# A change to a kernel

A Trainium2 kernel in raw Bass. Each change is traced through the code before it is run; then its result is given, and at the end why.

## The inputs

From the reference program:

~~~python
kernel_name = 'mk_dlrm_tower_d1_rec_r8_0fd68d'
~~~

The reference program's inputs, by name, type and shape:

~~~text
dense_ctx: float32 [512, 16]
ids: int32 [512, 32]
tbl_0: float32 [1000, 64]
tbl_1: float32 [1000, 64]
tbl_2: float32 [1000, 64]
tbl_3: float32 [12500, 64]
tbl_4: float32 [125000, 64]
tbl_5: float32 [12500, 64]
tbl_6: float32 [12500, 64]
tbl_7: float32 [1250, 64]
tbl_8: float32 [12500, 64]
tbl_9: float32 [12500, 64]
tbl_10: float32 [12500, 64]
tbl_11: float32 [12500, 64]
tbl_12: float32 [12500, 64]
tbl_13: float32 [12500, 64]
tbl_14: float32 [125000, 64]
tbl_15: float32 [1000, 64]
tbl_16: float32 [1000, 64]
tbl_17: float32 [12500, 64]
tbl_18: float32 [1250, 64]
tbl_19: float32 [12500, 64]
tbl_20: float32 [1250, 64]
tbl_21: float32 [12500, 64]
tbl_22: float32 [12500, 64]
tbl_23: float32 [1250, 64]
tbl_24: float32 [12500, 64]
tbl_25: float32 [1000, 64]
tbl_26: float32 [1000, 64]
tbl_27: float32 [1000, 64]
tbl_28: float32 [1000, 64]
tbl_29: float32 [1000, 64]
tbl_30: float32 [12500, 64]
tbl_31: float32 [12500, 64]
W_top1: float32 [512, 512]
b_top1: float32 [512]
W_top2: float32 [512, 256]
b_top2: float32 [256]
W_top3: float32 [256, 1]
L0_rec_kernel: float32 [64, 496, 64]
~~~

## The kernel

This version passes the check below.

~~~python
import concourse.bass as bass
from concourse import mybir
from contextlib import ExitStack
F32 = mybir.dt.float32
F32R = mybir.dt.float32r
I32 = mybir.dt.int32
MULT = mybir.AluOpType.mult
ADD = mybir.AluOpType.add
SUB = mybir.AluOpType.subtract
IS_EQUAL = mybir.AluOpType.is_equal
NOT_EQUAL = mybir.AluOpType.not_equal
COPY = mybir.ActivationFunctionType.Copy
RELU = mybir.ActivationFunctionType.Relu
P = 128
FEATURES, EMB, BATCH = 32, 64, 512
BTILES = BATCH // P
COUPLES = FEATURES // 2
TABLE_ROWS = (1000, 1000, 1000, 12500, 125000, 12500, 12500, 1250, 12500, 12500, 12500, 12500, 12500, 12500,
              125000, 1000, 1000, 12500, 1250, 12500, 1250, 12500, 12500, 1250, 12500, 1000, 1000, 1000, 1000,
              1000, 12500, 12500)
HOT = 6
HOT_ROWS = 1000
HOT_CHUNKS = 8
HOT_PARTS = HOT_ROWS // HOT_CHUNKS
HOT_COUPLES = HOT // 2
ORDER = [n for n in range(FEATURES) if TABLE_ROWS[n] == HOT_ROWS][:HOT]
ORDER += [n for n in range(FEATURES) if n not in ORDER]
TILES = [(j, m) for j in range(1, FEATURES) for m in range((j + 1) // 2)]
NTILES = len(TILES)
ROUND = 4
ROUNDS = NTILES // ROUND
CHUNK = 16
CHUNKS = NTILES // CHUNK
CHUNK_ROUNDS = CHUNK // ROUND
BLOCK_ROUNDS = P // (2 * ROUND)
BLOCKS = ROUNDS // BLOCK_ROUNDS
STRIP = 32
PAIRS = FEATURES * (FEATURES - 1) // 2
DENSE = 16
H1, H2 = 512, 256
H1T, H2T = H1 // P, H2 // P
X_SLOTS = 3
M_SLOTS = 3
HOT_SLOTS = 4
K_SLOTS = 3
PROD_SLOTS = 4
BIL_SLOTS = 3
def first_tile(couple):
    return couple * couple
def couple_round(couple):
    if couple == 0:
        return 0
    start, end = first_tile(couple - 1), first_tile(couple)
    return min(end // ROUND, max(-(-start // ROUND) + 1, (end - 12) // ROUND))
def chunk_round(q):
    return max(0, CHUNK_ROUNDS * q - 5)
def high_round(q):
    return max(q > 1, chunk_round(q) - 3)
def z_row(tile, second):
    r = tile // ROUND
    return r // BLOCK_ROUNDS, STRIP * (tile % ROUND) + 2 * (r % BLOCK_ROUNDS) + second
def build(nc, ids, ids_hot, tables, kpairs, dense_rows, w1, b1, w2, b2, w3, out):
    couples_at, chunks_at, high_at = {}, {}, {}
    for k in range(COUPLES):
        couples_at.setdefault(couple_round(k), []).append(k)
    for q in range(CHUNKS):
        chunks_at.setdefault(chunk_round(q), []).append(q)
        high_at.setdefault(high_round(q), []).append(q)
    ctx = ExitStack()
    with ctx:
        def sb(name, shape, dt=F32):
            return ctx.enter_context(nc.sbuf_tensor(name, shape, dt))
        def sem(name):
            return ctx.enter_context(nc.semaphore(name))
        ids_sb = sb("ids_sb", [P, BTILES, FEATURES], I32)
        x_rows = sb("x_rows", [P, X_SLOTS, BTILES, 2 * EMB])
        hot_row = sb("hot_row", [P, HOT_CHUNKS])
        hot_table = sb("hot_table", [P, 2, HOT_CHUNKS, 2, EMB], F32R)
        one_hot = sb("one_hot", [P, HOT_SLOTS, BATCH], F32R)
        ident = sb("ident", [P, P])
        x_t = sb("x_t", [P, COUPLES, BATCH])
        x_split = sb("x_split", [P, 2, 2, BATCH], F32R)
        moving = sb("moving", [P, M_SLOTS, 2, 2, BATCH], F32R)
        k_raw = sb("k_raw", [P, 2, CHUNK // 2 * P])
        k_split = sb("k_split", [P, 2, 2, CHUNK // 2 * P], F32R)
        k_st = sb("k_st", [P, K_SLOTS, CHUNK, P], F32R)
        prod = sb("prod", [P, PROD_SLOTS, 2, BATCH])
        pick = sb("pick", [P, 2 * STRIP - 2])
        late = sb("late", [P, 3, BLOCKS, BATCH])
        z_t = late[:, 0, :, :]
        dense_sb = late[:, 1, :, :]
        w1_sb = late[:, 2, :, :]
        b1_sb = sb("b1_sb", [P, H1T])
        w2_sb = sb("w2_sb", [P, H1T, H2])
        b2_sb = sb("b2_sb", [P, H2T])
        w3_sb = sb("w3_sb", [P, H2T])
        y_sb = sb("y_sb", [1, BATCH])
        early = late[:, :, :, :].rearrange("p a b n -> p (a b) n")
        hot_ids = early[:, 0:HOT, :].bitcast(I32)
        hot_raw = early[:, HOT:2 * HOT, :].rearrange("p f (c e) -> p f c e", e=EMB)
        h2_t = prod[:, 0, :, :]
        h1_t = prod[:, 1:3, :, :].rearrange("p a b n -> p (a b) n")
        bil = ctx.enter_context(nc.psum_tensor("bil", [P, BIL_SLOTS, 2, BATCH], F32))
        z_ps = ctx.enter_context(nc.psum_tensor("z_ps", [P, BATCH], F32))
        t_ps = ctx.enter_context(nc.psum_tensor("t_ps", [P, BATCH], F32))
        ids_in = sem("ids_in")
        weights_in = sem("weights_in")
        zeroed = sem("zeroed")
        pick_zeroed = sem("pick_zeroed")
        ident_ready = sem("ident_ready")
        pick_ready = sem("pick_ready")
        gathered = [sem(f"gathered{i}") for i in range(X_SLOTS)]
        rows_numbered = sem("rows_numbered")
        hot_in = [sem(f"hot_in{f}") for f in range(HOT)]
        hot_high = sem("hot_high")
        hot_low = sem("hot_low")
        hot_made = sem("hot_made")
        hot_used = sem("hot_used")
        hot_added = sem("hot_added")
        transposed = sem("transposed")
        x_high = sem("x_high")
        x_ready = sem("x_ready")
        x_low = sem("x_low")
        moving_ready = sem("moving_ready")
        k_in = [sem(f"k_in{i}") for i in range(2)]
        k_high = sem("k_high")
        k_low = sem("k_low")
        k_placed = [sem(f"k_placed{i}") for i in range(K_SLOTS)]
        bil_done = sem("bil_done")
        prod_done = sem("prod_done")
        summed = sem("summed")
        z_copied = sem("z_copied")
        h1_sum = sem("h1_sum")
        h1_ready = sem("h1_ready")
        h2_sum = sem("h2_sum")
        h2_ready = sem("h2_ready")
        y_sum = sem("y_sum")
        y_ready = sem("y_ready")
        y_out = sem("y_out")
        block = ctx.enter_context(nc.Block())
        @block.gpsimd
        def _(pool):
            pool.wait_ge(zeroed, 1)
            nc.gpsimd.affine_select(out=ident[:, :], in_=ident[:, :], compare_op=NOT_EQUAL, fill=1.0,
                                    base=0, pattern=[[-1, P]], channel_multiplier=1).then_inc(ident_ready, 1)
            nc.gpsimd.iota(hot_row[0:HOT_PARTS, :], pattern=[[1, HOT_CHUNKS]], base=0,
                           channel_multiplier=HOT_CHUNKS,
                           allow_small_or_imprecise_dtypes=True).then_inc(rows_numbered, 1)
            pool.wait_ge(ids_in, 16)
            for k in range(HOT_COUPLES, COUPLES):
                n = k - HOT_COUPLES
                if n >= X_SLOTS:
                    pool.wait_ge(transposed, n - X_SLOTS + 1)
                for half in range(2):
                    for c in range(BTILES):
                        nc.gpsimd.indirect_dma_start(
                            x_rows[:, n % X_SLOTS, c, half * EMB:(half + 1) * EMB], None, tables[2 * k + half],
                            bass.IndirectOffsetOnAxis(ap=ids_sb[:, c, 2 * k + half:2 * k + half + 1], axis=0),
                        ).then_inc(gathered[n % X_SLOTS], 16)
        @block.sync
        def _(sp):
            sp.dma_start(ids_sb[:, :, :], ids).then_inc(ids_in, 16)
            def load_hot(f):
                sp.dma_start(hot_ids[0:HOT_PARTS, f, :],
                             ids_hot[f:f + 1, :].broadcast_to([HOT_PARTS, BATCH])).then_inc(hot_in[f], 16)
                sp.dma_start(hot_raw[0:HOT_PARTS, f, :, :],
                             tables[f].rearrange("(p c) e -> p c e", c=HOT_CHUNKS)).then_inc(hot_in[f], 16)
            load_hot(0)
            sp.dma_start(k_raw[:, 0, :], kpairs[0, :, :]).then_inc(k_in[0], 16)
            load_hot(1)
            load_hot(2)
            sp.dma_start(k_raw[:, 1, :], kpairs[1, :, :]).then_inc(k_in[1], 16)
            for f in range(3, HOT):
                load_hot(f)
            half = CHUNK // 2
            for q in range(CHUNKS):
                if q == K_SLOTS:
                    sp.wait_ge(hot_low, HOT)
                    sp.wait_ge(hot_made, HOT_CHUNKS * HOT)
                    for dst, src in ((dense_sb, dense_rows), (w1_sb, w1), (b1_sb[:, :], b1),
                                     (w2_sb[:, :, :], w2), (b2_sb[:, :], b2), (w3_sb[:, :], w3)):
                        sp.dma_start(dst, src).then_inc(weights_in, 16)
                sp.wait_ge(k_high, q + 1)
                sp.wait_ge(k_low, q + 1)
                if q + 2 < CHUNKS:
                    sp.dma_start(k_raw[:, q % 2, :], kpairs[q + 2, :, :]).then_inc(k_in[q % 2], 16)
                if q >= K_SLOTS:
                    sp.wait_ge(bil_done, (q - K_SLOTS + 1) * CHUNK // 2)
                for tiles in range(2):
                    for part in range(2):
                        sp.dma_start(
                            k_st[part * EMB:(part + 1) * EMB, q % K_SLOTS, tiles * half:(tiles + 1) * half, :].bitcast(F32),
                            k_split[tiles * EMB:(tiles + 1) * EMB, q % 2, part, :].bitcast(F32).rearrange(
                                "p (t n) -> p t n", t=half),
                        ).then_inc(k_placed[q % K_SLOTS], 16)
            sp.wait_ge(y_ready, 1)
            sp.dma_start(out, y_sb[:, :]).then_inc(y_out, 16)
            sp.wait_ge(y_out, 16)
        @block.scalar
        def _(act):
            def split_k(q):
                act.wait_ge(k_in[q % 2], 16 * (q // 2 + 1))
                if q >= 2:
                    act.wait_ge(k_placed[(q - 2) % K_SLOTS], 64 * ((q - 2) // K_SLOTS + 1))
                nc.scalar.activation(k_split[:, q % 2, 0, :], k_raw[:, q % 2, :], COPY).then_inc(k_high, 1)
            def split_table(f):
                act.wait_ge(hot_in[f], 32)
                if f >= 2:
                    act.wait_ge(hot_used, HOT_CHUNKS * (f - 1))
                nc.scalar.activation(hot_table[0:HOT_PARTS, f % 2, :, 0, :], hot_raw[0:HOT_PARTS, f, :, :],
                                     COPY).then_inc(hot_high, 1)
            def wait_for_slot(k):
                if k >= M_SLOTS:
                    act.wait_ge(bil_done, (first_tile(k - M_SLOTS + 1) - 1) // 2 + 1)
                    if k - M_SLOTS < HOT_COUPLES:
                        act.wait_ge(hot_added, 2 * (k - M_SLOTS + 1))
            def prepare_hot(f):
                act.wait_ge(hot_used, HOT_CHUNKS * (f + 1))
                wait_for_slot(f // 2)
                for part in range(2):
                    for copy in range(2):
                        last = nc.scalar.activation(
                            moving[copy * EMB:(copy + 1) * EMB, f // 2 % M_SLOTS, f % 2, part, :],
                            (t_ps, z_ps)[f % 2][part * EMB:(part + 1) * EMB, :], COPY)
                last.then_inc(moving_ready, 1)
            def prepare_x(k):
                n = k - HOT_COUPLES
                act.wait_ge(transposed, n + 1)
                s = n % 2
                if n >= 2:
                    act.wait_ge(x_low, n - 1)
                nc.scalar.activation(x_split[:, s, 0, :], t_ps[:, :], COPY).then_inc(x_high, 1)
                wait_for_slot(k)
                for feature in range(2):
                    rows = slice(feature * EMB, (feature + 1) * EMB)
                    for part in range(2):
                        if part == 0:
                            act.wait_ge(x_high, n + 1)
                        else:
                            act.wait_ge(x_low, n + 1)
                        for copy in range(2):
                            last = nc.scalar.activation(
                                moving[copy * EMB:(copy + 1) * EMB, k % M_SLOTS, feature, part, :],
                                x_split[rows, s, part, :].bitcast(F32), COPY)
                    last.then_inc(moving_ready, 1)
                    if feature == 0:
                        nc.scalar.activation(x_t[:, k, :], t_ps[:, :], COPY).then_inc(x_ready, 1)
            split_table(0)
            split_table(1)
            for r in range(ROUNDS):
                for q in high_at.get(r, []):
                    split_k(q)
                for k in couples_at.get(r, []):
                    if k >= HOT_COUPLES:
                        prepare_x(k)
                        continue
                    for f in (2 * k, 2 * k + 1):
                        if f + 2 < HOT:
                            split_table(f + 2)
                        prepare_hot(f)
            act.wait_ge(weights_in, 16 * 6)
            for n in range(H1T):
                act.wait_ge(h1_sum, n + 1)
                nc.scalar.activation(h1_t[:, n, :], bil[:, n // 2, n % 2, :], RELU,
                                     bias=b1_sb[:, n:n + 1]).then_inc(h1_ready, 1)
            for n in range(H2T):
                act.wait_ge(h2_sum, n + 1)
                nc.scalar.activation(h2_t[:, n, :], bil[:, 2, n, :], RELU, bias=b2_sb[:, n:n + 1]).then_inc(h2_ready, 1)
            act.wait_ge(y_sum, 1)
            nc.scalar.activation(y_sb[:, :], t_ps[0:1, :], COPY).then_inc(y_ready, 1)
        @block.vector
        def _(dve):
            nc.vector.memset(ident[:, :], 0.0).then_inc(zeroed, 1)
            nc.vector.memset(pick[:, :], 0.0).then_inc(pick_zeroed, 1)
            dve.wait_ge(pick_zeroed, 1)
            nc.vector.memset(pick[0:EMB, STRIP - 2:STRIP - 1], 1.0)
            nc.vector.memset(pick[EMB:P, STRIP - 1:STRIP], 1.0).then_inc(pick_ready, 1)
            def split_k(q):
                dve.wait_ge(k_high, q + 1)
                nc.vector.tensor_tensor(k_split[:, q % 2, 1, :], k_raw[:, q % 2, :],
                                        k_split[:, q % 2, 0, :].bitcast(F32), SUB).then_inc(k_low, 1)
            def make_hot(f, add):
                dve.wait_ge(hot_high, f + 1)
                nc.vector.tensor_tensor(hot_table[0:HOT_PARTS, f % 2, :, 1, :], hot_raw[0:HOT_PARTS, f, :, :],
                                        hot_table[0:HOT_PARTS, f % 2, :, 0, :].bitcast(F32), SUB).then_inc(hot_low, 1)
                if f == 0:
                    dve.wait_ge(rows_numbered, 1)
                for c in range(HOT_CHUNKS):
                    if c == HOT_SLOTS and add:
                        add_hot(f - 1)
                    made = f * HOT_CHUNKS + c
                    if made >= HOT_SLOTS:
                        dve.wait_ge(hot_used, made - HOT_SLOTS + 1)
                    nc.vector.tensor_scalar(one_hot[0:HOT_PARTS, made % HOT_SLOTS, :], hot_ids[0:HOT_PARTS, f, :],
                                            hot_row[0:HOT_PARTS, c:c + 1], None, IS_EQUAL).then_inc(hot_made, 1)
            def add_hot(f):
                rows = slice(f % 2 * EMB, f % 2 * EMB + EMB)
                dve.wait_ge(moving_ready, f + 1)
                nc.vector.tensor_tensor(x_t[rows, f // 2, :], moving[EMB:P, f // 2 % M_SLOTS, f % 2, 0, :].bitcast(F32),
                                        moving[EMB:P, f // 2 % M_SLOTS, f % 2, 1, :].bitcast(F32),
                                        ADD).then_inc(hot_added, 1)
            def split_x(k):
                n = k - HOT_COUPLES
                s = n % 2
                dve.wait_ge(x_high, n + 1)
                if n >= 2:
                    dve.wait_ge(moving_ready, HOT + 2 * (n - 1))
                nc.vector.tensor_tensor(x_split[:, s, 1, :], t_ps[:, :],
                                        x_split[:, s, 0, :].bitcast(F32), SUB).then_inc(x_low, 1)
            starts = {first_tile(m + 1) - 1 for m in range(COUPLES)}
            def multiply(g):
                dve.wait_ge(bil_done, g + 1)
                if g >= PROD_SLOTS:
                    dve.wait_ge(summed, (g - PROD_SLOTS) // 2 + 1)
                if 2 * g in starts or 2 * g + 1 in starts:
                    m = max(TILES[2 * g][1], TILES[2 * g + 1][1])
                    if m < HOT_COUPLES:
                        dve.wait_ge(hot_added, 2 * m + 2)
                    else:
                        dve.wait_ge(x_ready, m - HOT_COUPLES + 1)
                ma, mb = TILES[2 * g][1], TILES[2 * g + 1][1]
                if mb == ma + 1:
                    nc.vector.tensor_tensor(prod[:, g % PROD_SLOTS, :, :], bil[:, g % BIL_SLOTS, :, :],
                                            x_t[:, ma:ma + 2, :], MULT).then_inc(prod_done, 1)
                else:
                    nc.vector.tensor_tensor(prod[:, g % PROD_SLOTS, 0, :], bil[:, g % BIL_SLOTS, 0, :],
                                            x_t[:, ma, :], MULT)
                    nc.vector.tensor_tensor(prod[:, g % PROD_SLOTS, 1, :], bil[:, g % BIL_SLOTS, 1, :],
                                            x_t[:, mb, :], MULT).then_inc(prod_done, 1)
            def finish_block(g):
                dve.wait_ge(summed, BLOCK_ROUNDS * (g + 1))
                if g == 0:
                    dve.wait_ge(weights_in, 16 * 6)
                nc.vector.tensor_tensor(z_t[:, g, :], z_ps[:, :], dense_sb[:, g, :], ADD).then_inc(z_copied, 1)
            for r in range(ROUNDS):
                for q in chunks_at.get(r, []):
                    split_k(q)
                early = [k for k in couples_at.get(r, []) if first_tile(k) // ROUND <= r]
                for k in early:
                    if k >= HOT_COUPLES:
                        split_x(k)
                hot = [f for k in couples_at.get(r, []) if k < HOT_COUPLES for f in (2 * k, 2 * k + 1)]
                for n, f in enumerate(hot):
                    make_hot(f, n > 0)
                if hot:
                    add_hot(hot[-1])
                multiply(2 * r)
                if r % BLOCK_ROUNDS == 1 and r > 1:
                    finish_block(r // BLOCK_ROUNDS - 1)
                for k in couples_at.get(r, []):
                    if k not in early and k >= HOT_COUPLES:
                        split_x(k)
                multiply(2 * r + 1)
            finish_block(BLOCKS - 1)
        @block.tensor
        def _(pe):
            def look_up(f):
                pe.wait_ge(hot_low, f + 1)
                if f >= 2:
                    pe.wait_ge(moving_ready, f - 1)
                for c in range(HOT_CHUNKS):
                    made = f * HOT_CHUNKS + c
                    pe.wait_ge(hot_made, made + 1)
                    nc.tensor.matmul(
                        (t_ps, z_ps)[f % 2][:, :], hot_table[0:HOT_PARTS, f % 2, c, :, :].rearrange("p a e -> p (a e)"),
                        one_hot[0:HOT_PARTS, made % HOT_SLOTS, :], start=(c == 0), stop=(c == HOT_CHUNKS - 1),
                    ).then_inc(hot_used, 1)
            def transpose(k):
                n = k - HOT_COUPLES
                slot = n % X_SLOTS
                pe.wait_ge(gathered[slot], 16 * 2 * BTILES * (n // X_SLOTS + 1))
                if n == 0:
                    pe.wait_ge(moving_ready, HOT)
                else:
                    pe.wait_ge(x_ready, n)
                    pe.wait_ge(x_low, n)
                for c in range(BTILES):
                    last = nc.tensor.transpose(t_ps[:, c * P:(c + 1) * P], x_rows[:, slot, c, :], ident[:, :])
                last.then_inc(transposed, 1)
            def contract(g):
                if g >= BIL_SLOTS:
                    pe.wait_ge(prod_done, g - BIL_SLOTS + 1)
                for t in range(2):
                    tile = 2 * g + t
                    j = TILES[tile][0]
                    for part in range(2):
                        last = nc.tensor.matmul(
                            bil[:, g % BIL_SLOTS, t, :], k_st[:, tile // CHUNK % K_SLOTS, tile % CHUNK, :],
                            moving[:, j // 2 % M_SLOTS, j % 2, part, :], start=(part == 0), stop=(part == 1))
                last.then_inc(bil_done, 1)
            def sum_round(r):
                g, s = r // BLOCK_ROUNDS, r % BLOCK_ROUNDS
                pe.wait_ge(prod_done, 2 * r + 2)
                if r == 0:
                    pe.wait_ge(moving_ready, HOT)
                if s == 0 and g >= 1:
                    pe.wait_ge(z_copied, g)
                for c in range(ROUND):
                    last = nc.tensor.matmul(
                        z_ps[c * STRIP:(c + 1) * STRIP, :],
                        pick[:, STRIP - 2 - 2 * s:2 * STRIP - 2 - 2 * s],
                        prod[:, (2 * r + c // 2) % PROD_SLOTS, c % 2, :],
                        start=(s == 0), stop=(s == BLOCK_ROUNDS - 1), tile_position=(0, c * STRIP))
                last.then_inc(summed, 1)
            pe.wait_ge(ident_ready, 1)
            pe.wait_ge(pick_ready, 1)
            ready = 0
            for r in range(ROUNDS):
                for k in couples_at.get(r, []):
                    if k < HOT_COUPLES:
                        look_up(2 * k)
                        look_up(2 * k + 1)
                    else:
                        transpose(k)
                if r % CHUNK_ROUNDS == 0:
                    q = r // CHUNK_ROUNDS
                    pe.wait_ge(k_placed[q % K_SLOTS], 64 * (q // K_SLOTS + 1))
                for g in (2 * r, 2 * r + 1):
                    need = max(TILES[2 * g][0], TILES[2 * g + 1][0]) + 1
                    if need > ready:
                        pe.wait_ge(moving_ready, need)
                        ready = need
                    contract(g)
                if r >= 1:
                    sum_round(r - 1)
            sum_round(ROUNDS - 1)
            pe.wait_ge(weights_in, 16 * 6)
            pe.wait_ge(z_copied, BLOCKS - 1)
            for n in range(H1T):
                cols = slice(n * P, (n + 1) * P)
                for g in range(BLOCKS - 1):
                    nc.tensor.matmul(bil[:, n // 2, n % 2, :], w1_sb[:, g, cols], z_t[:, g, :],
                                     start=(g == 0), stop=False)
            pe.wait_ge(z_copied, BLOCKS)
            for n in range(H1T):
                nc.tensor.matmul(bil[:, n // 2, n % 2, :], w1_sb[:, BLOCKS - 1, n * P:(n + 1) * P],
                                 z_t[:, BLOCKS - 1, :], start=False, stop=True).then_inc(h1_sum, 1)
            for n in range(H1T):
                pe.wait_ge(h1_ready, n + 1)
                for m in range(H2T):
                    last = nc.tensor.matmul(bil[:, 2, m, :], w2_sb[:, n, m * P:(m + 1) * P], h1_t[:, n, :],
                                            start=(n == 0), stop=(n == H1T - 1))
                    if n == H1T - 1:
                        last.then_inc(h2_sum, 1)
            for m in range(H2T):
                pe.wait_ge(h2_ready, m + 1)
                last = nc.tensor.matmul(t_ps[0:1, :], w3_sb[:, m:m + 1], h2_t[:, m, :],
                                        start=(m == 0), stop=(m == H2T - 1))
            last.then_inc(y_sum, 1)
def kernel(**inputs):
    import numpy as np
    import concourse.bacc as bacc
    from concourse.bass_utils import run_bass_kernel_spmd
    first, second = np.triu_indices(FEATURES, k=1)
    number = {(int(i), int(j)): n for n, (i, j) in enumerate(zip(first, second))}
    def pair(tile, h):
        j, m = TILES[tile]
        if 2 * m + h == j:
            return PAIRS, False
        a, b = ORDER[2 * m + h], ORDER[j]
        return number[min(a, b), max(a, b)], b < a
    weight = np.asarray(inputs["L0_rec_kernel"])
    both = np.concatenate([weight.transpose(1, 0, 2), weight.transpose(1, 2, 0), np.zeros((1, EMB, EMB), weight.dtype)])
    pairs = [pair(t, h) for t in range(NTILES) for h in range(2)]
    padded = both[[2 * PAIRS if n == PAIRS else n + PAIRS * turned for n, turned in pairs]].transpose(1, 0, 2)
    kpairs = padded.reshape(EMB, CHUNKS, 2, CHUNK // 2 * P).transpose(1, 2, 0, 3).reshape(
        CHUNKS, P, CHUNK // 2 * P)
    w1 = np.asarray(inputs["W_top1"])
    row_of = np.full((BLOCKS, P), PAIRS)
    for t in range(NTILES):
        for h in range(2):
            row_of[z_row(t, h)] = pair(t, h)[0]
    dense_of = np.full((BLOCKS, P), DENSE)
    paddings = [z_row(t, 1) for t, (j, m) in enumerate(TILES) if 2 * m + 1 == j]
    for d, at in enumerate(paddings):
        row_of[at], dense_of[at] = PAIRS + d, d
    w1_rows = w1[row_of]
    dense = np.asarray(inputs["dense_ctx"]).T
    dense_rows = np.concatenate([dense, np.zeros((1, BATCH), dense.dtype)], axis=0)[dense_of]
    ids = np.asarray(inputs["ids"])[:, ORDER]
    arrays = {
        "ids": ids.reshape(BTILES, P, FEATURES).transpose(1, 0, 2),
        "ids_hot": ids[:, :HOT].T,
        **{f"tbl_{n}": np.asarray(inputs[f"tbl_{n}"]) for n in range(FEATURES)},
        "kpairs": kpairs,
        "dense_rows": dense_rows.transpose(1, 0, 2),
        "w1": w1_rows.transpose(1, 0, 2),
        "b1": np.asarray(inputs["b_top1"]).reshape(H1T, P).T,
        "w2": np.asarray(inputs["W_top2"]).reshape(H1T, P, H2).transpose(1, 0, 2),
        "b2": np.asarray(inputs["b_top2"]).reshape(H2T, P).T,
        "w3": np.asarray(inputs["W_top3"]).reshape(H2T, P).T,
    }
    nc = bacc.Bacc("TRN2", target_bir_lowering=False, num_devices=1)
    aps = {}
    for name in list(arrays):
        array = np.ascontiguousarray(arrays.pop(name))
        arrays[name + "_dram"] = array
        aps[name] = nc.dram_tensor(name + "_dram", array.shape, mybir.dt.from_np(array.dtype),
                                   kind="ExternalInput").ap()
    out = nc.dram_tensor("out_dram", (BATCH, 1), F32, kind="ExternalOutput").ap()
    build(nc, aps["ids"], aps["ids_hot"], [aps[f"tbl_{n}"] for n in ORDER], aps["kpairs"], aps["dense_rows"], aps["w1"], aps["b1"], aps["w2"], aps["b2"], aps["w3"], out.rearrange("b o -> o b"))
    result = run_bass_kernel_spmd(nc, [arrays], core_ids=[0])
    return result.results[0]["out_dram"]
~~~

## The check

Each version is built for the chip and then run in the instruction-level simulator with its race detector on. The run must end, and the outputs must be finite and agree with the reference within bounds. A version can fail by a data race, a semaphore race, a deadlock, NaN or inf, wrong values, a read of memory that it has not written, or a refusal by the build. The simulator fills memory that was never written with NaN and refuses most reads of bytes that still belong to an earlier tile. The race detector takes semaphore waits and drains, with what follows from them, as order. Queue order serves between TensorE's matmuls and transposes, except in the row-tile case below; on another engine it does not order a compute instruction's write after an earlier compute instruction's read, whatever the distance. It also counts as data races, when nothing orders them, two engines on one PSUM bank and 32-partition quadrant, reads included; two matmuls from different row tiles of one tiling mode into one bank and quadrant; and two Pool instructions in which different Q7 cores both read or both write the same 16 partitions, the cores being counted from each operand's start partition. A wait on an engine's compute instruction covers its earlier compute instructions. Most reads of SBUF or PSUM bytes last written under another tensor's name are refused, padding included.

## Change 1, to the kernel above

~~~diff
--- before.py
+++ after.py
@@ -18,13 +18,16 @@
 TABLE_ROWS = (1000, 1000, 1000, 12500, 125000, 12500, 12500, 1250, 12500, 12500, 12500, 12500, 12500, 12500,
               125000, 1000, 1000, 12500, 1250, 12500, 1250, 12500, 12500, 1250, 12500, 1000, 1000, 1000, 1000,
               1000, 12500, 12500)
-HOT = 6
+HOT_COUPLES = (0, 2, 4)
+GATHERED = tuple(k for k in range(COUPLES) if k not in HOT_COUPLES)
+HOT = 2 * len(HOT_COUPLES)
 HOT_ROWS = 1000
 HOT_CHUNKS = 8
 HOT_PARTS = HOT_ROWS // HOT_CHUNKS
-HOT_COUPLES = HOT // 2
-ORDER = [n for n in range(FEATURES) if TABLE_ROWS[n] == HOT_ROWS][:HOT]
-ORDER += [n for n in range(FEATURES) if n not in ORDER]
+HOT_FEATURES = [n for n in range(FEATURES) if TABLE_ROWS[n] == HOT_ROWS][:HOT]
+COLD_FEATURES = [n for n in range(FEATURES) if n not in HOT_FEATURES]
+ORDER = [HOT_FEATURES[2 * HOT_COUPLES.index(k) + h] if k in HOT_COUPLES else
+         COLD_FEATURES[2 * GATHERED.index(k) + h] for k in range(COUPLES) for h in range(2)]
 TILES = [(j, m) for j in range(1, FEATURES) for m in range((j + 1) // 2)]
 NTILES = len(TILES)
 ROUND = 4
@@ -47,6 +50,8 @@
 BIL_SLOTS = 3
 def first_tile(couple):
     return couple * couple
+def position(f):
+    return 2 * HOT_COUPLES[f // 2] + f % 2
 def couple_round(couple):
     if couple == 0:
         return 0
@@ -147,8 +152,7 @@
                            channel_multiplier=HOT_CHUNKS,
                            allow_small_or_imprecise_dtypes=True).then_inc(rows_numbered, 1)
             pool.wait_ge(ids_in, 16)
-            for k in range(HOT_COUPLES, COUPLES):
-                n = k - HOT_COUPLES
+            for n, k in enumerate(GATHERED):
                 if n >= X_SLOTS:
                     pool.wait_ge(transposed, n - X_SLOTS + 1)
                 for half in range(2):
@@ -164,7 +168,7 @@
                 sp.dma_start(hot_ids[0:HOT_PARTS, f, :],
                              ids_hot[f:f + 1, :].broadcast_to([HOT_PARTS, BATCH])).then_inc(hot_in[f], 16)
                 sp.dma_start(hot_raw[0:HOT_PARTS, f, :, :],
-                             tables[f].rearrange("(p c) e -> p c e", c=HOT_CHUNKS)).then_inc(hot_in[f], 16)
+                             tables[position(f)].rearrange("(p c) e -> p c e", c=HOT_CHUNKS)).then_inc(hot_in[f], 16)
             load_hot(0)
             sp.dma_start(k_raw[:, 0, :], kpairs[0, :, :]).then_inc(k_in[0], 16)
             load_hot(1)
@@ -212,19 +216,20 @@
             def wait_for_slot(k):
                 if k >= M_SLOTS:
                     act.wait_ge(bil_done, (first_tile(k - M_SLOTS + 1) - 1) // 2 + 1)
-                    if k - M_SLOTS < HOT_COUPLES:
-                        act.wait_ge(hot_added, 2 * (k - M_SLOTS + 1))
+                    if k - M_SLOTS in HOT_COUPLES:
+                        act.wait_ge(hot_added, 2 * HOT_COUPLES.index(k - M_SLOTS) + 2)
             def prepare_hot(f):
+                k = HOT_COUPLES[f // 2]
                 act.wait_ge(hot_used, HOT_CHUNKS * (f + 1))
-                wait_for_slot(f // 2)
+                wait_for_slot(k)
                 for part in range(2):
                     for copy in range(2):
                         last = nc.scalar.activation(
-                            moving[copy * EMB:(copy + 1) * EMB, f // 2 % M_SLOTS, f % 2, part, :],
-                            (t_ps, z_ps)[f % 2][part * EMB:(part + 1) * EMB, :], COPY)
+                            moving[copy * EMB:(copy + 1) * EMB, k % M_SLOTS, f % 2, part, :],
+                            t_ps[part * EMB:(part + 1) * EMB, :], COPY)
                 last.then_inc(moving_ready, 1)
             def prepare_x(k):
-                n = k - HOT_COUPLES
+                n = GATHERED.index(k)
                 act.wait_ge(transposed, n + 1)
                 s = n % 2
                 if n >= 2:
@@ -251,10 +256,10 @@
                 for q in high_at.get(r, []):
                     split_k(q)
                 for k in couples_at.get(r, []):
-                    if k >= HOT_COUPLES:
+                    if k in GATHERED:
                         prepare_x(k)
                         continue
-                    for f in (2 * k, 2 * k + 1):
+                    for f in range(2 * HOT_COUPLES.index(k), 2 * HOT_COUPLES.index(k) + 2):
                         if f + 2 < HOT:
                             split_table(f + 2)
                         prepare_hot(f)
@@ -295,16 +300,17 @@
                                             hot_row[0:HOT_PARTS, c:c + 1], None, IS_EQUAL).then_inc(hot_made, 1)
             def add_hot(f):
                 rows = slice(f % 2 * EMB, f % 2 * EMB + EMB)
-                dve.wait_ge(moving_ready, f + 1)
-                nc.vector.tensor_tensor(x_t[rows, f // 2, :], moving[EMB:P, f // 2 % M_SLOTS, f % 2, 0, :].bitcast(F32),
-                                        moving[EMB:P, f // 2 % M_SLOTS, f % 2, 1, :].bitcast(F32),
+                k = HOT_COUPLES[f // 2]
+                dve.wait_ge(moving_ready, position(f) + 1)
+                nc.vector.tensor_tensor(x_t[rows, k, :], moving[EMB:P, k % M_SLOTS, f % 2, 0, :].bitcast(F32),
+                                        moving[EMB:P, k % M_SLOTS, f % 2, 1, :].bitcast(F32),
                                         ADD).then_inc(hot_added, 1)
             def split_x(k):
-                n = k - HOT_COUPLES
+                n = GATHERED.index(k)
                 s = n % 2
                 dve.wait_ge(x_high, n + 1)
                 if n >= 2:
-                    dve.wait_ge(moving_ready, HOT + 2 * (n - 1))
+                    dve.wait_ge(moving_ready, 2 * GATHERED[n - 2] + 2)
                 nc.vector.tensor_tensor(x_split[:, s, 1, :], t_ps[:, :],
                                         x_split[:, s, 0, :].bitcast(F32), SUB).then_inc(x_low, 1)
             starts = {first_tile(m + 1) - 1 for m in range(COUPLES)}
@@ -312,12 +318,13 @@
                 dve.wait_ge(bil_done, g + 1)
                 if g >= PROD_SLOTS:
                     dve.wait_ge(summed, (g - PROD_SLOTS) // 2 + 1)
-                if 2 * g in starts or 2 * g + 1 in starts:
-                    m = max(TILES[2 * g][1], TILES[2 * g + 1][1])
-                    if m < HOT_COUPLES:
-                        dve.wait_ge(hot_added, 2 * m + 2)
-                    else:
-                        dve.wait_ge(x_ready, m - HOT_COUPLES + 1)
+                for tile in (2 * g, 2 * g + 1):
+                    m = TILES[tile][1]
+                    if tile in starts:
+                        if m in GATHERED:
+                            dve.wait_ge(x_ready, GATHERED.index(m) + 1)
+                        else:
+                            dve.wait_ge(hot_added, 2 * HOT_COUPLES.index(m) + 2)
                 ma, mb = TILES[2 * g][1], TILES[2 * g + 1][1]
                 if mb == ma + 1:
                     nc.vector.tensor_tensor(prod[:, g % PROD_SLOTS, :, :], bil[:, g % BIL_SLOTS, :, :],
@@ -337,9 +344,9 @@
                     split_k(q)
                 early = [k for k in couples_at.get(r, []) if first_tile(k) // ROUND <= r]
                 for k in early:
-                    if k >= HOT_COUPLES:
+                    if k in GATHERED:
                         split_x(k)
-                hot = [f for k in couples_at.get(r, []) if k < HOT_COUPLES for f in (2 * k, 2 * k + 1)]
+                hot = [f for f in range(HOT) if HOT_COUPLES[f // 2] in couples_at.get(r, [])]
                 for n, f in enumerate(hot):
                     make_hot(f, n > 0)
                 if hot:
@@ -348,7 +355,7 @@
                 if r % BLOCK_ROUNDS == 1 and r > 1:
                     finish_block(r // BLOCK_ROUNDS - 1)
                 for k in couples_at.get(r, []):
-                    if k not in early and k >= HOT_COUPLES:
+                    if k not in early and k in GATHERED:
                         split_x(k)
                 multiply(2 * r + 1)
             finish_block(BLOCKS - 1)
@@ -356,22 +363,22 @@
         def _(pe):
             def look_up(f):
                 pe.wait_ge(hot_low, f + 1)
-                if f >= 2:
-                    pe.wait_ge(moving_ready, f - 1)
+                if position(f) >= 1:
+                    pe.wait_ge(moving_ready, position(f))
                 for c in range(HOT_CHUNKS):
                     made = f * HOT_CHUNKS + c
                     pe.wait_ge(hot_made, made + 1)
                     nc.tensor.matmul(
-                        (t_ps, z_ps)[f % 2][:, :], hot_table[0:HOT_PARTS, f % 2, c, :, :].rearrange("p a e -> p (a e)"),
+                        t_ps[:, :], hot_table[0:HOT_PARTS, f % 2, c, :, :].rearrange("p a e -> p (a e)"),
                         one_hot[0:HOT_PARTS, made % HOT_SLOTS, :], start=(c == 0), stop=(c == HOT_CHUNKS - 1),
                     ).then_inc(hot_used, 1)
             def transpose(k):
-                n = k - HOT_COUPLES
+                n = GATHERED.index(k)
                 slot = n % X_SLOTS
                 pe.wait_ge(gathered[slot], 16 * 2 * BTILES * (n // X_SLOTS + 1))
-                if n == 0:
-                    pe.wait_ge(moving_ready, HOT)
-                else:
+                if k - 1 in HOT_COUPLES:
+                    pe.wait_ge(moving_ready, 2 * k)
+                elif k >= 1:
                     pe.wait_ge(x_ready, n)
                     pe.wait_ge(x_low, n)
                 for c in range(BTILES):
@@ -391,8 +398,6 @@
             def sum_round(r):
                 g, s = r // BLOCK_ROUNDS, r % BLOCK_ROUNDS
                 pe.wait_ge(prod_done, 2 * r + 2)
-                if r == 0:
-                    pe.wait_ge(moving_ready, HOT)
                 if s == 0 and g >= 1:
                     pe.wait_ge(z_copied, g)
                 for c in range(ROUND):
@@ -407,9 +412,9 @@
             ready = 0
             for r in range(ROUNDS):
                 for k in couples_at.get(r, []):
-                    if k < HOT_COUPLES:
-                        look_up(2 * k)
-                        look_up(2 * k + 1)
+                    if k in HOT_COUPLES:
+                        look_up(2 * HOT_COUPLES.index(k))
+                        look_up(2 * HOT_COUPLES.index(k) + 1)
                     else:
                         transpose(k)
                 if r % CHUNK_ROUNDS == 0:
@@ -480,7 +485,7 @@
     ids = np.asarray(inputs["ids"])[:, ORDER]
     arrays = {
         "ids": ids.reshape(BTILES, P, FEATURES).transpose(1, 0, 2),
-        "ids_hot": ids[:, :HOT].T,
+        "ids_hot": ids[:, [position(f) for f in range(HOT)]].T,
         **{f"tbl_{n}": np.asarray(inputs[f"tbl_{n}"]) for n in range(FEATURES)},
         "kpairs": kpairs,
         "dense_rows": dense_rows.transpose(1, 0, 2),
~~~

### Trace

1. The diff, hunk by hunk.
 - `HOT_COUPLES` becomes (0, 2, 4), `GATHERED` = (1, 3, 5..15), and HOT stays 6. `ORDER` interleaves hot and cold features.
 - `position(f)` maps hot f 0..5 to positions 0, 1, 4, 5, 8, 9.
 - Pool: n enumerates `GATHERED`. Slots are n % 3 of `x_rows`.
 - SP: `tables[position(f)]` feeds `hot_raw`.
 - ScalarE: `wait_for_slot`, `prepare_hot` (now only `t_ps`), `prepare_x` and the round loop.
 - VectorE: `add_hot`, `split_x`, `multiply`, the `hot` list.
 - TensorE: `look_up` always into `t_ps` with a wait on `moving_ready`; `transpose` waits; `sum_round(0)` loses its wait.
 - Host: `ids_hot` columns.

2. Rounds by `couple_round`. k=1: start 0, end 1, max(1, -3) = 1, min(0, 1) = 0. k=2: start 1, end 4, min(1, max(2, -2)) = 1. k=3: start 4, end 9, min(2, max(2, -1)) = 2. k=4: start 9, end 16, min(4, max(4, 1)) = 4. k=5: start 16, end 25, min(6, max(5, 3)) = 5. k=6: start 25, end 36, min(9, max(8, 6)) = 8. k=7: start 36, end 49, min(12, max(10, 9)) = 10. k=8: start 49, end 64, min(16, max(14, 13)) = 14. Couples 0 and 1 share round 0; 2 is in round 1, 3 in round 2, 4 in round 4.

3. Round 0 on VectorE. `early` holds k with `first_tile(k) // ROUND <= 0`: 0 and 1. The code runs `split_x` for every early gathered k first, so `split_x(1)` precedes `make_hot(0)`. It waits `x_high >= 1`. Does anything needed for `x_high` depend on `make_hot`? ScalarE raises `x_high` in `prepare_x(1)`, after `prepare_hot(0)` and `prepare_hot(1)` in its own queue, since `couples_at[0]` is [0, 1]. `prepare_hot(0)` waits `hot_used >= 8`.

4. `hot_used` is raised by `look_up(0)` on TensorE, which first waits `hot_low >= 1`. The first increment of `hot_low` is in `make_hot(0)` on VectorE. That instruction sits behind `split_x(1)`. The cycle is: VectorE at `dve.wait_ge(x_high, n + 1)` with n = 0; ScalarE at `act.wait_ge(hot_used, HOT_CHUNKS * (f + 1))` with f = 0; TensorE at `pe.wait_ge(hot_low, f + 1)`.

5. Is there another route to `x_high`? Its only increment is in `prepare_x`. The transpose of couple 1 also sits behind `look_up(0)` and `look_up(1)` on TensorE, so `transposed` stays 0 too. In the old code round 0 held only hot couples on these paths, and the first gathered couple was 3 in round 2. The `early` order did not matter there. The check that couple 1 truly lands in round 0: `end // ROUND` = `first_tile(1) // 4` = 1 // 4 = 0, and `max(-(-0 // 4) + 1, (1 - 12) // 4)` = max(1, -3) = 1, so min is 0. `couples_at[0]` is built in increasing k, giving [0, 1].

6. Could VectorE pass `split_k` before that? Round 0 `chunks_at`: `chunk_round(0)` = max(0, -5) = 0 and `chunk_round(1)` = max(0, 4 - 5) = 0, so `split_k(0)` and `split_k(1)` come first. They wait `k_high` 1 and 2. ScalarE issues these from `high_round(0)` = max(False, -3) = 0 and `high_round(1)` = 0, ahead of the couples. Each `split_k(q)` there waits only `k_in`, which SP raises unconditionally. `split_table(0)` and `split_table(1)` wait `hot_in` alone. So VectorE reaches `split_x(1)` and stays there.

7. ScalarE before `prepare_hot(0)` also runs `split_table(2)`, which waits `hot_used >= 8`. ScalarE therefore stalls at `act.wait_ge(hot_used, HOT_CHUNKS * (f - 1))` with f = 2, one line earlier than step 4 named. The value and the dependence are the same, and `hot_used` stays 0.

8. Remaining places, briefly.
 - `t_ps` rewrites: `look_up(1)` waits `moving_ready >= 1`, raised after ScalarE has copied `t_ps` for position 0. `look_up(2)` has position 4 and waits 4, which covers couple 1's two `prepare_x` increments. The `x_t` copy from `t_ps` is issued before the second feature's increment, and that wait covers earlier ScalarE instructions. VectorE's `split_x` read is covered through `x_low`, which ScalarE awaited.
 - `transpose(3)`: k - 1 = 2 is hot, so it waits `moving_ready >= 6`, the count after couples 0, 1, 2. `transpose(6)` has n = 3 and waits `x_ready >= 3`, after couple 5. These close.
 - `sum_round(0)` writes `z_ps`, which no lookup uses now, so the removed wait has no reader left to protect.
 - `split_x(5)`, n = 2, waits `2 * GATHERED[0] + 2` = 4: couple 1's reads of `x_split` slot 0 are done. That closes.
 - `wait_for_slot(3)`: k - 3 = 0, hot, so `hot_added >= 2`. For k = 5 it is `hot_added >= 4`, for k = 7 it is 6. These match the index order.
 - Host and tables: `tables` follows `ORDER`, and `tables[position(0)]` is a hot table of 1000 rows, so the rearrange by 8 fits. `ids_hot` picks the same positions.

9. Does the simulator meet some other fault before the stall? What runs earlier is the loads, the k splits, SP's placement of chunks 0 and 1 into `k_st`, the pool gathers for the first three gathered couples, and the constants. None of their buffers or waits moved, apart from the positions in `tables` and the columns of `ids_sb` that are read. `ids` columns and `tables` both follow `ORDER`, so gather indices remain in their own table's range. The SP queue's waits are ordinary and hold up behind `k_high` and `k_low`, with no access to the late area until `hot_made >= 48`, which is never reached. No build refusal arises: the new operands are the old kinds, `t_ps` is read by ScalarE at start partitions 0 and 64, and no allocation grew.

10. Weighing. The one certain fault is the three-engine cycle in round 0: VectorE waits on `x_high`, ScalarE on `hot_used`, TensorE on `hot_low`, and the increment of `hot_low` lies behind VectorE's wait. It does not depend on timing. The other moved waits close on their counts. The forecast is that the run stops with all three engines waiting, before any output is written.

Verdict before the run: it deadlocks (chance of passing: 3 in 100).

### Result

The version deadlocked.

~~~text
DeadlockException: Deadlock detected!
simulate(): machine quiescent with 22 timeline(s) still parked — deadlock:
  core 0 I-132: parked on SemWait { wait: SyncWait { sync_type: semaphore, id: 121, ant_name: Some("transposed"), wait_mode: sem_ge_imm, wait_value: Some(1), wait_reg: None }, receive_overhead_ns: 8 }
  core 0 I-1474: parked on SemWait { wait: SyncWait { sync_type: semaphore, id: 117, ant_name: Some("hot_low"), wait_mode: sem_ge_imm, wait_value: Some(1), wait_reg: None }, receive_overhead_ns: 12 }
  core 0 I-412: parked on SemWait { wait: SyncWait { sync_type: semaphore, id: 128, ant_name: Some("k_high"), wait_mode: sem_ge_imm, wait_value: Some(3), wait_reg: None }, receive_overhead_ns: 0 }
  core 0 I-543: parked on SemWait { wait: SyncWait { sync_type: semaphore, id: 119, ant_name: Some("hot_used"), wait_mode: sem_ge_imm, wait_value: Some(8), wait_reg: None }, receive_overhead_ns: 8 }
  core 0 I-875: parked on SemWait { wait: SyncWait { sync_type: semaphore, id: 122, ant_name: Some("x_high"), wait_mode: sem_ge_imm, wait_value: Some(1), wait_reg: None }, receive_overhead_ns: 7 }
[cut]
~~~

## Trying a fix

Steps 3, 4 and 7 found it: I-875 (`x_high` >= 1) is VectorE, I-543 (`hot_used` >= 8) ScalarE, I-1474 (`hot_low` >= 1) TensorE. VectorE must serve round 0 in couple order, so the early `split_x` loop belongs behind the hot work.

~~~diff
--- before.py
+++ after.py
@@ -344,7 +344,4 @@
                     split_k(q)
                 early = [k for k in couples_at.get(r, []) if first_tile(k) // ROUND <= r]
-                for k in early:
-                    if k in GATHERED:
-                        split_x(k)
                 hot = [f for f in range(HOT) if HOT_COUPLES[f // 2] in couples_at.get(r, [])]
                 for n, f in enumerate(hot):
@@ -352,4 +349,7 @@
                 if hot:
                     add_hot(hot[-1])
+                for k in early:
+                    if k in GATHERED:
+                        split_x(k)
                 multiply(2 * r)
                 if r % BLOCK_ROUNDS == 1 and r > 1:
~~~

`make_hot(0)` now raises `hot_low` first, the lookups finish, and `transpose(1)` passes at `moving_ready` >= 2 before `split_x(1)` waits. `multiply(0)` still follows the split, as `contract(0)` needs `moving_ready` >= 3. Only round 0 mixes both kinds. Rounds 1 and 4 close on their counts, and SP's wait for `hot_low` >= 6 ends in round 4, before chunk 3 is needed in round 12. A hidden race over `t_ps` is the remaining, small risk. Chance of passing: 90 in 100.

The patched version passed the check.

The run confirms that serving the hot couple first on VectorE cures the deadlock, and it shows no race over `t_ps`; the patched version was not run on a chip. One sentence of the try is too strong: nothing puts `transpose(1)` before `split_x(1)` starts to wait, since it also waits for the gathers; it only has to come before that wait can pass. No wait is added, and the interleaving of change 1 stays. No other round holds both kinds, so only round 0's order changes. The order is still by kind: a round with a gathered couple ahead of a hot one would need a walk in couple order in the same block.

## Why change 1 failed

The deciding rule comes from the code: a wait cannot pass if its only increment lies behind another wait that depends on it.

In the original kernel the "gathered first" order was safe because no round held both kinds: couples 0 to 2 are in rounds 0 and 1, couple 3 is in round 2.

A chip would hang too (not run): the Trainium skill's page on debugging hangs lists an unsatisfiable set of semaphore waits as a cause.

The trace in hindsight. The forecast was right. Steps 3 to 5 decided it. Step 4 is false where it puts ScalarE at "`act.wait_ge(hot_used, HOT_CHUNKS * (f + 1))` with f = 0": `split_table(2)` comes first and waits `HOT_CHUNKS * (f - 1)` = 8. Step 7 corrects this; the message prints only the value 8, so the code decides between the two. Step 9 is false where it says that SP has "no access to the late area until `hot_made >= 48`": `load_hot` writes `hot_ids` and `hot_raw`, which are views of `late`, before any wait. Of SP's accesses to the late area, only those of the weight loads wait for 48, so the forecast does not change. Its list of what runs before the stall also leaves out `split_table(0)` and `split_table(1)`, which step 6 names; they read those loads and write `hot_table`, as before the change. The message bears out that VectorE gets past both `split_k` calls to `x_high`. The moved waits that step 8 closes stand unchanged in the patched version, which passed. No step rested on left-out lines.

To carry over. When a reordering lets two kinds of work share a round that had held only one kind, compare each engine's order of the two kinds within that round and follow the waits around for a cycle.
